# Filler matmuls that keep the TensorE clock up in the attention and gating pipeline of the first phase

A Trainium2 kernel in raw Bass, reviewed for correctness before it was run.

## The reference

~~~python
import numpy as np
import jax
import jax.numpy as jnp
def _softmax(x, axis=-1):
    return jax.nn.softmax(x, axis=axis)
def _gelu(x):
    return jax.nn.gelu(x, approximate=True)
def _silu(x):
    return jax.nn.silu(x)
def _sigmoid(x):
    return jax.nn.sigmoid(x)
def _layernorm(x, axis=-1, eps=1e-05):
    m = jnp.mean(x, axis=axis, keepdims=True)
    v = jnp.var(x, axis=axis, keepdims=True)
    return (x - m) / jnp.sqrt(v + eps)
def _scatter_add(tgt, idx, src, axis=0):
    return tgt.at[idx].add(src)
def _segment_sum(src, seg, n):
    return jax.ops.segment_sum(src, seg, n)
kernel_name = 'mk_flamingo_gated_d2_seqx_r4_4772d9'
def setup_inputs(seed: int=0):
    np.random.seed(seed)
    _w = jnp.asarray
    def _rec_inputs():
        import jax
        import jax.numpy as jnp
        _rk = jax.random.key(seed)
        x = -0.0003929 + 0.9999 * jax.random.normal(jax.random.fold_in(_rk, 1), (2, 1024, 256), jnp.float32)
        _lenS = 1024 - jax.random.randint(jax.random.fold_in(_rk, 7), (2,), 0, max(1, 1024 // 4) + 1, jnp.int32)
        _lenS2 = 64 - jax.random.randint(jax.random.fold_in(_rk, 8), (2,), 0, max(1, 64 // 4) + 1, jnp.int32)
        _ctx_1024P = jax.random.normal(jax.random.fold_in(_rk, 11), (2, 16, 256), jnp.float32)
        _ctx_1024c = jax.random.dirichlet(jax.random.fold_in(_rk, 511), 0.3 * jnp.ones((16,), jnp.float32), (2, 64))
        _ctx_1024t = jnp.einsum('bsk,bkd->bsd', _ctx_1024c, _ctx_1024P)
        _ctx_1024t = _ctx_1024t * jax.lax.rsqrt(jnp.mean(jnp.square(_ctx_1024t)) + 1e-12) * 0.953939
        ctx_1024 = 2.81802e-05 + 1.00001 * (_ctx_1024t + 0.3 * jax.random.normal(jax.random.fold_in(_rk, 611), (2, 64, 256), jnp.float32))
        _g = jax.random.normal(jax.random.fold_in(_rk, 9001), (2, 2), jnp.float32)
        _g = jnp.sign(_g) * jnp.maximum(jnp.abs(_g), 1.0) + (_g == 0) * 1.0
        g_xattn = _g[0]
        g_ffn = _g[1]
        return (x, ctx_1024, g_xattn, g_ffn)
    x, ctx_1024, g_xattn, g_ffn = _rec_inputs()
    def _L0_xattn_setup():
        import jax, jax.numpy as jnp
        import numpy as np
        B, S, C = (8, 512, 256)
        key = jax.random.key(seed)
        ks = jax.random.split(key, 9)
        scale = 1.0 / np.sqrt(C)
        return {'x1': jax.random.normal(ks[0], (B, S, C), jnp.float32), 'x2': jax.random.normal(ks[1], (B, S, C), jnp.float32), 'x3': jax.random.normal(ks[2], (B, S, C), jnp.float32), 'Wq': jax.random.normal(ks[3], (C, C), jnp.float32) * scale, 'bq': jax.random.normal(ks[4], (C,), jnp.float32) * scale, 'Wk': jax.random.normal(ks[5], (C, C), jnp.float32) * scale, 'bk': jax.random.normal(ks[6], (C,), jnp.float32) * scale, 'Wv': jax.random.normal(ks[7], (C, C), jnp.float32) * scale, 'bv': jax.random.normal(ks[8], (C,), jnp.float32) * scale}
    _L0_xattn_all = _L0_xattn_setup()
    _L0_xattn_in = {k: v for k, v in _L0_xattn_all.items() if k in ('Wq', 'bq', 'Wk', 'bk', 'Wv', 'bv')}
    del _L0_xattn_all
    def _L0_ffn_setup():
        import jax, jax.numpy as jnp
        import numpy as np
        B, S, D = (2, 1024, 256)
        H = 128
        E = 16
        K = 2
        key = jax.random.key(seed)
        k1, k2, k3, k4, k5 = jax.random.split(key, 5)
        scale = 0.02
        return {'hidden_states': jax.random.normal(k1, (B, S, D), jnp.float32), 'gate_w': jax.random.normal(k2, (D, E), jnp.float32) * scale, 'w1': jax.random.normal(k3, (E, D, H), jnp.float32) * scale, 'w3': jax.random.normal(k4, (E, D, H), jnp.float32) * scale, 'w2': jax.random.normal(k5, (E, H, D), jnp.float32) * scale}
    _L0_ffn_all = _L0_ffn_setup()
    _L0_ffn_in = {k: v for k, v in _L0_ffn_all.items() if k in ('gate_w', 'w1', 'w3', 'w2')}
    del _L0_ffn_all
    def _L1_xattn_setup():
        import jax, jax.numpy as jnp
        import numpy as np
        D1, D2, D3 = (256, 256, 256)
        key = jax.random.key(seed)
        k1, k2, kw, kb = jax.random.split(key, 4)
        x1 = jax.random.normal(k1, (8, 512, D1), dtype=jnp.float32)
        x2 = jax.random.normal(k2, (8, 512, D2), dtype=jnp.float32)
        bound = 1.0 / np.sqrt(D1 + D2)
        W = jax.random.uniform(kw, (D3, D1 + D2), minval=-bound, maxval=bound, dtype=jnp.float32)
        b = jax.random.uniform(kb, (D3,), minval=-bound, maxval=bound, dtype=jnp.float32)
        return {'x1': x1, 'x2': x2, 'W': W, 'b': b}
    _L1_xattn_all = _L1_xattn_setup()
    _L1_xattn_in = {k: v for k, v in _L1_xattn_all.items() if k in ('W', 'b')}
    del _L1_xattn_all
    def _L1_ffn_setup():
        import jax, jax.numpy as jnp
        import numpy as np
        D_IN, D_HID = (256, 1024)
        def _ternary(key, shape):
            return jax.random.randint(key, shape, -1, 2).astype(jnp.float32)
        def _tlin(x, w, s):
            return jnp.einsum('bsi,oi->bso', x, w) * s
        key = jax.random.key(seed)
        ks = jax.random.split(key, 12)
        inv = lambda fan: 1.0 / np.sqrt(fan).astype(np.float32)
        return {'x': jax.random.normal(ks[0], (4, 512, D_IN), dtype=jnp.float32), 'w1_w': _ternary(ks[1], (D_HID, D_IN)), 'w1_s': jax.random.uniform(ks[2], (D_HID,), dtype=jnp.float32) * inv(D_IN), 'w2_w': _ternary(ks[3], (D_HID, D_IN)), 'w2_s': jax.random.uniform(ks[4], (D_HID,), dtype=jnp.float32) * inv(D_IN), 'h1_w': _ternary(ks[5], (D_HID, D_HID)), 'h1_s': jax.random.uniform(ks[6], (D_HID,), dtype=jnp.float32) * inv(D_HID), 'h2_w': _ternary(ks[7], (D_HID, D_HID)), 'h2_s': jax.random.uniform(ks[8], (D_HID,), dtype=jnp.float32) * inv(D_HID), 'w3_w': _ternary(ks[9], (D_IN, D_HID)), 'w3_s': jax.random.uniform(ks[10], (D_IN,), dtype=jnp.float32) * inv(D_HID)}
    _L1_ffn_all = _L1_ffn_setup()
    _L1_ffn_in = {k: v for k, v in _L1_ffn_all.items() if k in ('w1_w', 'w1_s', 'w2_w', 'w2_s', 'h1_w', 'h1_s', 'h2_w', 'h2_s', 'w3_w', 'w3_s')}
    del _L1_ffn_all
    return {'x': x, 'ctx_1024': ctx_1024, 'g_xattn': g_xattn, 'g_ffn': g_ffn, 'L0_xattn_Wq': _L0_xattn_in['Wq'], 'L0_xattn_bq': _L0_xattn_in['bq'], 'L0_xattn_Wk': _L0_xattn_in['Wk'], 'L0_xattn_bk': _L0_xattn_in['bk'], 'L0_xattn_Wv': _L0_xattn_in['Wv'], 'L0_xattn_bv': _L0_xattn_in['bv'], 'L0_ffn_gate_w': _L0_ffn_in['gate_w'], 'L0_ffn_w1': _L0_ffn_in['w1'], 'L0_ffn_w3': _L0_ffn_in['w3'], 'L0_ffn_w2': _L0_ffn_in['w2'], 'L1_xattn_W': _L1_xattn_in['W'], 'L1_xattn_b': _L1_xattn_in['b'], 'L1_ffn_w1_w': _L1_ffn_in['w1_w'], 'L1_ffn_w1_s': _L1_ffn_in['w1_s'], 'L1_ffn_w2_w': _L1_ffn_in['w2_w'], 'L1_ffn_w2_s': _L1_ffn_in['w2_s'], 'L1_ffn_h1_w': _L1_ffn_in['h1_w'], 'L1_ffn_h1_s': _L1_ffn_in['h1_s'], 'L1_ffn_h2_w': _L1_ffn_in['h2_w'], 'L1_ffn_h2_s': _L1_ffn_in['h2_s'], 'L1_ffn_w3_w': _L1_ffn_in['w3_w'], 'L1_ffn_w3_s': _L1_ffn_in['w3_s']}
def reference(x, ctx_1024, g_xattn, g_ffn, L0_xattn_Wq, L0_xattn_bq, L0_xattn_Wk, L0_xattn_bk, L0_xattn_Wv, L0_xattn_bv, L0_ffn_gate_w, L0_ffn_w1, L0_ffn_w3, L0_ffn_w2, L1_xattn_W, L1_xattn_b, L1_ffn_w1_w, L1_ffn_w1_s, L1_ffn_w2_w, L1_ffn_w2_s, L1_ffn_h1_w, L1_ffn_h1_s, L1_ffn_h2_w, L1_ffn_h2_s, L1_ffn_w3_w, L1_ffn_w3_s):
    import jax
    import jax.numpy as jnp
    def _L0_xattn_ref(x1, x2, x3, Wq, bq, Wk, bk, Wv, bv):
        import jax, jax.numpy as jnp
        import numpy as np
        B, S, C = (8, 512, 256)
        q = jnp.einsum('bsc,dc->bsd', x1, Wq) + bq
        k = jnp.einsum('bsc,dc->bsd', x2, Wk) + bk
        v = jnp.einsum('bsc,dc->bsd', x3, Wv) + bv
        scores = jnp.einsum('bqd,bkd->bqk', q, k)
        attn = jax.nn.softmax(scores, axis=-1)
        return jnp.einsum('bqk,bkd->bqd', attn, v)
    def _L0_ffn_ref(hidden_states, gate_w, w1, w3, w2):
        import jax, jax.numpy as jnp
        import numpy as np
        B, S, D = (2, 1024, 256)
        H = 128
        E = 16
        K = 2
        b, s, d = hidden_states.shape
        x = hidden_states.reshape(-1, d)
        T = x.shape[0]
        scores = jax.nn.softmax(x @ gate_w, axis=-1)
        topk_w, topk_idx = jax.lax.top_k(scores, K)
        topk_w = topk_w / jnp.sum(topk_w, axis=-1, keepdims=True)
        comb = jnp.zeros((T, E), x.dtype).at[jnp.arange(T)[:, None], topk_idx].add(topk_w)
        h = jax.nn.silu(jnp.einsum('td,edh->teh', x, w1)) * jnp.einsum('td,edh->teh', x, w3)
        y = jnp.einsum('teh,ehd,te->td', h, w2, comb)
        return y.reshape(b, s, d) + hidden_states
    def _L1_xattn_ref(x1, x2, W, b):
        import jax, jax.numpy as jnp
        import numpy as np
        D1, D2, D3 = (256, 256, 256)
        d1 = x1.shape[-1]
        W1 = W[:, :d1]
        W2 = W[:, d1:]
        part1 = jnp.einsum('bld,ed->ble', x1, W1)
        part2 = jnp.einsum('bld,ed->be', x2, W2) / x2.shape[1]
        return part1 + part2[:, None, :] + b
    def _L1_ffn_ref(x, w1_w, w1_s, w2_w, w2_s, h1_w, h1_s, h2_w, h2_s, w3_w, w3_s):
        import jax, jax.numpy as jnp
        import numpy as np
        D_IN, D_HID = (256, 1024)
        def _ternary(key, shape):
            return jax.random.randint(key, shape, -1, 2).astype(jnp.float32)
        def _tlin(x, w, s):
            return jnp.einsum('bsi,oi->bso', x, w) * s
        h = jax.nn.silu(_tlin(x, w1_w, w1_s)) * _tlin(x, w2_w, w2_s)
        h = jax.nn.gelu(_tlin(h, h1_w, h1_s), approximate=False)
        h = jax.nn.gelu(_tlin(h, h2_w, h2_s), approximate=False)
        return _tlin(h, w3_w, w3_s)
    x = x + jnp.tanh(g_xattn[0]) * _L0_xattn_ref(_layernorm(x, axis=-1), ctx_1024, ctx_1024, L0_xattn_Wq, L0_xattn_bq, L0_xattn_Wk, L0_xattn_bk, L0_xattn_Wv, L0_xattn_bv)
    x = x + jnp.tanh(g_ffn[0]) * _L0_ffn_ref(_layernorm(x, axis=-1), L0_ffn_gate_w, L0_ffn_w1, L0_ffn_w3, L0_ffn_w2)
    x = x + jnp.tanh(g_xattn[1]) * _L1_xattn_ref(_layernorm(x, axis=-1), ctx_1024, L1_xattn_W, L1_xattn_b)
    x = x + jnp.tanh(g_ffn[1]) * _L1_ffn_ref(_layernorm(x, axis=-1), L1_ffn_w1_w, L1_ffn_w1_s, L1_ffn_w2_w, L1_ffn_w2_s, L1_ffn_h1_w, L1_ffn_h1_s, L1_ffn_h2_w, L1_ffn_h2_s, L1_ffn_w3_w, L1_ffn_w3_s)
    return x
_drawn_inputs = setup_inputs
def setup_inputs(seed=0):
    import zlib
    import numpy as np
    out = dict(_drawn_inputs(seed))
    spreads = {'g_ffn': (-1.0, 0.2)}
    factors = {}
    for name, (base, spread) in spreads.items():
        noise = np.random.default_rng([zlib.crc32(name.encode()), seed]).standard_normal(out[name].shape)
        drawn = base * np.exp(spread * noise) if base else spread * noise
        out[name] = jnp.asarray(drawn.astype(out[name].dtype))
    for name, factor in factors.items():
        out[name] = (out[name] * factor).astype(out[name].dtype)
    return out
~~~

## The kernel before

This version passed the check below.

Parts that the change does not touch are left out, as marked.

~~~python
from contextlib import ExitStack
import concourse.bass as bass
from concourse import mybir
F32 = mybir.dt.float32
F32R = mybir.dt.float32r
I32 = mybir.dt.int32
U32 = mybir.dt.uint32
F16 = mybir.dt.float16
ALU = mybir.AluOpType
ACT = mybir.ActivationFunctionType
AX = mybir.AxisListType
P = 128
D = 256
DK = D // P
T = 2048
NT = T // P
TG = 4
GN = TG * P
NG = NT // TG
NB = 2
KEYS = 64
E = 16
H = 128
TOPK = 2
F = 1024
FK = F // P
PANEL = 512
NPAN = FK + 2 * 2 * FK + DK * FK * P // PANEL
EXP_COLS = DK * 2 * H + D
EPS = 1e-5
NBLK = T * TOPK // P + E
LATE = 16
C_BQ, C_BK, C_S1, C_S2, C_H1, C_H2, C_N = 0, 2, 4, 12, 20, 28, 36
R_BV, R_B1, R_S3, R_G, R_N = 0, 256, 512, 768, 772
K_TRI, K_R = 0, P
K_B = K_R + P
K_E = K_B + NBLK
K_TOK = K_E + E
K_SEG = K_TOK + NT
K_N = K_SEG + E * NT
# ... lines 41 to 52 left out
def flamingo_kernel(nc, x, ctxT, cols, rows, wq, wkT, wvT, gate, experts, w1T, w2T, panels, consts, identity, out):
    with ExitStack() as ctx:
# ... lines 55 to 63 left out
        def psum(name):
            return ctx.enter_context(nc.psum_tensor(name, [P, 512], F32))
        def sem(name):
            return ctx.enter_context(nc.semaphore(name))
# ... lines 68 to 74 left out
        X, _ = place("X", [P, NT, D])
# ... lines 76 to 94 left out
        LN = 4
# ... lines 96 to 124 left out
        EH, EL = put("EH", [P, E * EXP_COLS], F32R), put("EL", [P, E * EXP_COLS], F32R)
# ... lines 126 to 137 left out
        QK = put("QK", [P, DK, P])
        qkrow = put("qkrow", [1, NB, TG, KEYS])
        V = put("V", [KEYS, NB, D])
        csum = put("csum", [P, DK * NB])
        xb = put("xb", [P, NG, TG, D])
        NES = 4
        ES = put("ES", [P, NES, EXP_COLS])
# ... lines 145 to 177 left out
        STAGES = 4
# ... lines 179 to 189 left out
        LG = TG * KEYS
# ... lines 191 to 221 left out
        xb_dram = nc.dram_tensor("xb_dram", (T, D), F32, kind="Internal").ap()
        ys_dram = nc.dram_tensor("ys_dram", (NBLK * P, D), F32, kind="Internal").ap()
        KEY_LOADS, OTHER_LOADS = 5, 6
        BODY = 8
# ... lines 226 to 733 left out
                if more:
                    low4(g + 1)
                for q in range(2):
                    eng.wait_ge(f_w3[q], g + 1)
                    ins = eng.tensor_tensor(outb[:, 2 * q:2 * q + 2, :], bank[4 + q][:, :].rearrange("p (t d) -> p t d", t=2),
                                            w3s[:, :].unsqueeze(1).to_broadcast([P, 2, D]), ALU.mult)
                    ins.then_inc(f_w3r, 1)
                    if not more:
                        half = slice(2 * q, 2 * q + 2)
                        eng.wait_ge(f_w3r, 2 * g + q + 2)
                        eng.tensor_tensor(outb[:, half, :], outb[:, half, :], X[:, g * TG + 2 * q:g * TG + 2 * q + 2, :],
                                          ALU.add).then_inc(f_out, 1)
                own.restart()
            x2(0)
            low3(0)
            x3(0)
            low4(0)
            own.restart()
            with eng.Fori(0, NG - 1) as g:
                ffn(g, True)
            ffn(NG - 1, False)
        @block.scalar
        def _(eng):
            own = Chain(eng, act_own)
            def norm(src, dst, which, g):
                normalise(eng, src, dst, which, g)
            done = [0]
            def split_high(n):
                for e in range(done[0], min(E, done[0] + n)):
                    eng.wait_ge(dma_exp[e % NES], 16 * (e // NES + 1))
                    eng.activation(EH[:, e * EXP_COLS:(e + 1) * EXP_COLS], ES[:, e % NES, :],
                                   ACT.Copy).then_inc(act_eh, 1)
                done[0] += n
            norm(tiles(0), lambda j: xa[:, 0, j, :], 0, 0)
            eng.wait_ge(pe_setup, 1)
            for d in range(DK):
                eng.activation(kT[:, d, :], bank[0][:, d * P:(d + 1) * P], ACT.Identity,
                               bias=colv[:, C_BK + d:C_BK + d + 1]).then_inc(act_setup, 1)
            def empty(dst, b, ready, n, done_sem):
                eng.wait_ge(ready, n)
                for k in range(DK):
                    ins = eng.activation(dst[:, k, :], bank[b + k][:, :], ACT.Copy)
                    ins.then_inc(done_sem, 1)
            for k in range(NG + 3):
                if k < NG:
                    empty(xaT, 0, pe_xaT, k + 1, act_xaT)
                if 1 <= k <= NG:
                    eng.wait_ge(pe_pT, k)
                    eng.activation(pT[:, :], bank[3][0:KEYS, :], ACT.Copy).then_inc(act_pT, 1)
                if 2 <= k < NG + 2:
                    norm(tiles(k - 2), lambda j: xb[:, k - 2, j, :], 1, k - 2)
                if k >= 3:
                    rows_ = lt[:, (k - 3) * TG:(k - 2) * TG, :]
                    eng.wait_ge(dve_lt, k - 2)
                    eng.activation(rows_, rows_, ACT.Exp).then_inc(act_lt, 1)
                split_high(1)
                if k + 1 < NG:
                    if k >= 1:
                        eng.wait_ge(pe_xaT, k)
                    norm(tiles(k + 1), lambda j: xa[:, (k + 1) % 2, j, :], 0, k + 1)
                if 2 <= k < NG + 2:
                    empty(xbT, 6, pe_xbT, k - 1, act_xbT)
                if k < NG:
                    eng.wait_ge(dve_s, k + 1)
                    eng.activation(pr[:, k % 2, :, :], pr[:, k % 2, :, :], ACT.Exp).then_inc(act_p, 1)
                if k == 0:
                    eng.wait_ge(pe_setup, 4)
                    eng.activation(tg[:, :], bank[6][:, D:D + 4], ACT.Tanh).then_inc(act_setup, 1)
                split_high({NG: 0, NG + 1: E}.get(k, 2))
            def high_x(i, b):
                eng.wait_ge(b_tx, i + 1)
                eng.activation(bxh[:, b, :, :].rearrange("p k n -> p (k n)"), bank[b][:, 0:DK * P],
                               ACT.Copy).then_inc(b_xh, 1)
            def silu(i, b):
                eng.wait_ge(b_gu, i + 1)
                eng.activation(bsg[:, b, :], bank[2 + b][:, 0:H], ACT.Silu).then_inc(b_si, 1)
            def high_h(i, b):
                eng.wait_ge(b_th, i + 1)
                eng.activation(bhh[:, b, :], bank[4 + b][:, 0:P], ACT.Copy).then_inc(b_hh, 1)
            def rows_out(i, b, c4):
                eng.wait_ge(b_y, i + 1)
                eng.wait_ge(dma_ys[c4 % 4], 16 * (i // 4) + 16 if isinstance(i, int) else 4 * (i - c4) + 16 * (c4 // 4) + 16)
                eng.activation(yb[:, c4 % 4, :], bank[6 + b][:, 0:D], ACT.Copy).then_inc(b_ye, 1)
            def round_panel(w, c):
                eng.wait_ge(dma_pan[c % STAGES], 16 * (w // STAGES) + 16 if isinstance(w, int)
                            else 4 * (w - c) + 16 * (c // STAGES) + 16)
                dst = panel_place(w) if isinstance(w, int) else Wr[:, bass.ds(w * PANEL, PANEL)]
                if isinstance(w, int) and w >= NPAN - LATE + 2:
                    eng.wait_ge(dve_pan, w - 1)
                hold(eng, w)
                eng.activation(dst, panel_stage(c), ACT.Copy).then_inc(act_pan, 1)
            def act_block(i, c):
                whole = isinstance(i, int)
                if not whole or i + 1 < NBLK:
                    high_x(i + 1, (c + 1) % 2)
                if not whole or i in range(NPAN):
                    round_panel(i, c)
                if not whole or 0 <= i < NBLK:
                    silu(i, c % 2)
                if not whole or 1 <= i <= NBLK:
                    high_h(i - 1, (c - 1) % 2)
                if not whole or 2 <= i <= NBLK + 1:
                    rows_out(i - 2, c % 2, c - 2)
            eng.activation(unused[:, :], ones[:, 0:1], ACT.Silu)
            blocks(eng, act_block, NBLK + 1)
            def norm3(g):
                norm(tiles(g), lambda j: xn[:, j, :], 2, g)
            def norm4(g):
                norm(tiles(g), lambda j: xn[:, j, :], 3, g)
            def high(g, ready, done_sem):
                eng.wait_ge(ready, g + 1)
                for k in range(DK):
                    eng.activation(xTh[:, k, :], bank[6 + k][:, :], ACT.Copy).then_inc(done_sem, 1)
            def ffn(g, more):
                g3 = 3 * g
                for m in range(FK + 1):
                    if m < FK:
                        eng.wait_ge(f_pe[m], g3 + 1)
                        if m < 3:
                            eng.wait_ge(f_hl[m + 5], g3 + 1)
                        else:
                            eng.wait_ge(f_hl[m - 3], g3 + 1 + 1)
                        eng.activation(sg[:, m % 3, :], bank[2 * (m % 2)][:, :], ACT.Silu,
                                       scale=colv[:, C_S1 + m:C_S1 + m + 1]).then_inc(f_act[m], 1)
                    if m > 0:
                        eng.wait_ge(f_h[m - 1], g + 1)
                        eng.activation(hA[0][:, m - 1, :], sg[:, (m - 1) % 3, :], ACT.Copy).then_inc(f_hh[m - 1], 1)
                for layer, c in ((1, C_H1), (2, C_H2)):
                    for m in range(FK):
                        eng.wait_ge(f_pe[m], g3 + (layer + 1))
                        if m < 3:
                            eng.wait_ge(f_hl[m + 5], g3 + layer + 1)
                        else:
                            eng.wait_ge(f_hl[m - 3], g3 + (layer + 1) + 1)
                        eng.activation(sg[:, (8 * layer + m) % 3, :], bank[m % 4][:, :], ACT.Gelu,
                                       scale=colv[:, c + m:c + m + 1]).then_inc(f_act[m], 1)
                        if more and layer == 1 and m == 3:
                            norm3(g + 1)
                        if more and layer == 1 and m == 7:
                            high(g + 1, n_T, n_h3)
                        if more and layer == 2 and m == 4:
                            norm4(g + 1)
                if more:
                    high(g + 1, n_T4, n_h4)
            norm3(0)
            high(0, n_T, n_h3)
            norm4(0)
            high(0, n_T4, n_h4)
            with eng.Fori(0, NG - 1) as g:
                ffn(g, True)
            ffn(NG - 1, False)
        @block.tensor
        def _(eng):
            mm = eng.matmul
            def three(dst, lhs, rhs, first, last):
                mm(dst, lhs[0], rhs[1], start=first, stop=False)
                mm(dst, lhs[1], rhs[0], start=False, stop=False)
                return mm(dst, lhs[0], rhs[0], start=False, stop=last)
            eng.wait_ge(dma_k, 16 * KEY_LOADS)
            eng.wait_ge(pool_const, 1)
            for d in range(DK):
                for k in range(DK):
                    ins = mm(bank[0][:, d * P:(d + 1) * P], WkT[:, k, d * P:(d + 1) * P], ctxTs[:, k, :],
                             start=k == 0, stop=k == DK - 1)
            ins.then_inc(pe_setup, 1)
            eng.wait_ge(act_setup, 2)
            for c in range(DK):
                for k in range(DK):
                    mm(bank[4][:, c * P:(c + 1) * P], Wq[:, k, c * P:(c + 1) * P], kT[:, k, :], start=k == 0, stop=k == DK - 1)
            for k in range(DK):
                ins = mm(bank[5][0:1, 0:P], colv[:, C_BQ + k:C_BQ + k + 1], kT[:, k, :], start=k == 0, stop=k == DK - 1)
            ins.then_inc(pe_setup, 1)
            def rest_of_setup():
                eng.wait_ge(dma_w, 16 * OTHER_LOADS)
                for b in range(NB):
                    dst = bank[7][0:KEYS, b * D:(b + 1) * D]
                    mm(dst, ones[:, 0:KEYS], rowv[:, R_BV:R_BV + D], start=True, stop=False)
                    for k in range(DK):
                        mm(dst, ctxTs[:, k, b * KEYS:(b + 1) * KEYS], WvT[:, k, :], start=False, stop=k == DK - 1)
                mm(bank[6][:, 0:D + 4], ones[:, :], rowv[:, R_S3:R_G + 4], start=True, stop=True).then_inc(pe_setup, 1)
                for b in range(NB):
                    dst = bank[3][:, b * D:(b + 1) * D]
                    mm(dst, ones[:, :], rowv[:, R_B1:R_B1 + D], start=True, stop=False)
                    for k in range(DK):
                        ins = mm(dst, cmean[:, k * NB + b, :], W2T[:, k, :], start=False, stop=k == DK - 1)
                ins.then_inc(pe_setup, 1)
            def transposes(src, b, which, g, sem_done):
                for j in range(TG):
                    eng.wait_ge(ln_done[which], TG * g + j + 1)
                    for k in range(DK):
                        ins = eng.transpose(bank[b + k][:, j * P:(j + 1) * P], src[:, j, k * P:(k + 1) * P], ident[:, :])
                ins.then_inc(sem_done, 1)
            def keep_clock(dst, n):
                for _ in range(n):
                    mm(dst[:, 0:P], ident[:, :], ident[:, :], start=True, stop=True)
            def scores(g):
                b = g // (NG // NB)
                eng.wait_ge(dve_s, g)
                if g >= 3:
                    eng.wait_ge(dve_lt, g - 2)
                keep_clock(bank[2], 0)
                eng.wait_ge(act_xaT, 2 * g + 2)
                mm(bank[2][:, 0:TG * KEYS], ones[:, :], qkrow[:, b, :, :].rearrange("p t n -> p (t n)"),
                   start=True, stop=False, skip_group_check=True)
                for j in range(TG):
                    for k in range(DK):
                        ins = mm(bank[2][:, j * KEYS:(j + 1) * KEYS], xaT[:, k, j * P:(j + 1) * P],
                                 QK[:, k, b * KEYS:(b + 1) * KEYS], start=False,
                                 stop=k == DK - 1, skip_group_check=True)
                ins.then_inc(pe_s, 1)
            def attend(g):
                b = g // (NG // NB)
                if g > 0:
                    eng.wait_ge(ln_var[1], g)
                keep_clock(bank[4], 0)
                eng.wait_ge(act_pT, g + 1)
                for j in range(TG):
                    ins = mm(bank[4 + j // 2][:, (j % 2) * D:(j % 2 + 1) * D], pT[:, j * P:(j + 1) * P], V[:, b, :],
                             start=True, stop=True)
                    if j % 2:
                        ins.then_inc(pe_o, 1)
            def logits(g):
                eng.wait_ge(dve_s, min(NG, g + 3))
                if g > 0:
                    eng.wait_ge(dve_lt, g)
                keep_clock(bank[4], 0)
                eng.wait_ge(act_xbT, 2 * g + 2)
                for j in range(TG):
                    for k in range(DK):
                        ins = mm(bank[2][:, LG + j * E:LG + (j + 1) * E], xbT[:, k, j * P:(j + 1) * P], gw[:, k, :],
                                 start=k == 0, stop=k == DK - 1)
                ins.then_inc(pe_lg, 1)
            for k in range(NG + 3):
                if k < NG:
                    transposes(xa[:, k % 2, :, :], 0, 0, k, pe_xaT)
                if k == 0:
                    eng.wait_ge(dve_setup, 2)
                if k == 1:
                    eng.wait_ge(dve_setup, 3)
                if 1 <= k <= NG:
                    eng.wait_ge(act_p, k)
                    for j in range(TG):
                        ins = eng.transpose(bank[3][0:KEYS, j * P:(j + 1) * P], pr[:, (k - 1) % 2, j, :], ident[:, :])
                    ins.then_inc(pe_pT, 1)
                if k >= 3:
                    logits(k - 3)
                if 1 <= k <= NG:
                    attend(k - 1)
                if k < NG:
                    scores(k)
                if k == 0:
                    rest_of_setup()
                if 2 <= k < NG + 2:
                    eng.wait_ge(act_xbT, 2 * (k - 2))
                    keep_clock(bank[6], 0)
                    transposes(xb[:, k - 2, :, :], 6, 1, k - 2, pe_xbT)
            eng.wait_ge(dve_both, NG)
            rhs = both[:, :, :].rearrange("p e t -> p (e t)")
            mm(bank[0][:, 0:E * NT], kc[:, K_TRI:K_TRI + P], rhs, start=True, stop=True)
            mm(bank[1][:, 0:E * NT], ones128[:, :], rhs, start=True, stop=True).then_inc(pe_rank, 1)
            for n in range(TOPK * NT):
                if n % NT == 0:
                    eng.wait_ge(dve_oh, n // NT + 1)
                ins = mm(bank[2][:, 0:NBLK], ohr[:, n, :], ohb[:, n // NT, n % NT, :], start=n == 0, stop=n == TOPK * NT - 1)
            ins.then_inc(pe_perm, 1)
            def load_offsets(i, c):
                _, values = nc.values_load_multi_w_load_instructions(
                    eoff[0:1, bass.ds(i, BODY + 2)], engines=(mybir.EngineType.PE,), min_val=0, max_val=(E - 1) * EXP_COLS,
                    skip_runtime_bounds_check_because="DVE has bounded them")
                offsets.clear()
                offsets.update({c - 2 + n: v for n, v in enumerate(values)})
            def x_columns(i, b, c4):
                eng.wait_ge(dma_xg[c4 % 4], 16 * (i // 4) + 16 if isinstance(i, int) else 4 * (i - c4) + 16 * (c4 // 4) + 16)
                if not isinstance(i, int) or i >= 2:
                    eng.wait_ge(b_xl, i - 1)
                for k in range(DK):
                    ins = eng.transpose(bank[b][:, k * P:(k + 1) * P], xg[:, c4 % 4, k * P:(k + 1) * P], ident[:, :])
                ins.then_inc(b_tx, 1)
            def gate_up(i, b, at_):
                eng.wait_ge(b_xl, i + 1)
                if not isinstance(i, int) or i >= 2:
                    eng.wait_ge(b_h, i - 1)
                for k in range(DK):
                    w = bass.ds(at_ + k * 2 * H, 2 * H)
                    ins = three(bank[2 + b][:, 0:2 * H], (bxh[:, b, k, :], bxl[:, b, k, :]), (EH[:, w], EL[:, w]),
                                k == 0, k == DK - 1)
                ins.then_inc(b_gu, 1)
            def h_columns(i, b):
                eng.wait_ge(b_h, i + 1)
                if not isinstance(i, int) or i >= 2:
                    eng.wait_ge(b_hl, i - 1)
                eng.transpose(bank[4 + b][:, 0:P], bh[:, b, :], ident[:, :]).then_inc(b_th, 1)
            def down(i, b, at_):
                eng.wait_ge(b_hl, i + 1)
                if not isinstance(i, int) or i >= 2:
                    eng.wait_ge(b_ye, i - 1)
                w = bass.ds(at_ + 2 * DK * H, D)
                three(bank[6 + b][:, 0:D], (bhh[:, b, :], bhl[:, b, :]), (EH[:, w], EL[:, w]), True, True).then_inc(b_y, 1)
            def pe_block(i, c):
                whole = isinstance(i, int)
                if not whole or i + 1 < NBLK:
                    x_columns(i + 1, (c + 1) % 2, c + 1)
                if not whole or 0 <= i < NBLK:
                    gate_up(i, c % 2, offsets[c])
                if not whole or 1 <= i <= NBLK:
                    h_columns(i - 1, (c - 1) % 2)
                if not whole or 2 <= i <= NBLK + 1:
                    down(i - 2, c % 2, offsets[c - 2])
            offsets = {}
            eng.wait_ge(dve_perm, 2)
            eng.wait_ge(pool_el, E)
            blocks(eng, pe_block, NBLK + 1, load_offsets)
            def T3(g):
                if not (isinstance(g, int) and g == 0):
                    eng.wait_ge(n_l4, g)
                transposes(xn, 6, 2, g, n_T)
            def part1(g):
                eng.wait_ge(n_l3, g + 1)
                for j in range(TG):
                    dst = bank[6 + j // 2][:, (j % 2) * D:(j % 2 + 1) * D]
                    for k in range(DK):
                        ins = three(dst, (xTh[:, k, j * P:(j + 1) * P], xTl[:, k, j * P:(j + 1) * P]),
                                    (W1h[:, k, :], W1l[:, k, :]), k == 0, k == DK - 1)
                    if j % 2:
                        ins.then_inc(n_p1, 1)
            def T4(g):
                transposes(xn, 6, 3, g, n_T4)
            def ffn(g, more, general):
                g3 = 3 * g
                panel = [0]
                def low_part(count):
                    w = panel[0]
                    panel[0] += 1
                    eng.wait_ge(lo_ready, g * NPAN + (w + 3))
                    return Wlo[:, w % 2, :]
                for m in range(FK):
                    if m >= 2:
                        eng.wait_ge(f_h[m - 2], g + 1)
                    elif m == 0:
                        eng.wait_ge(n_l4, g + 1)
                        eng.wait_ge(f_act[5], g3 + 1)
                    else:
                        eng.wait_ge(f_act[7], g3 + 1)
                    w = Wr[:, m * PANEL:(m + 1) * PANEL].rearrange("p (u k n) -> p u k n", u=2, k=DK)
                    lo = low_part(1).rearrange("p (u k n) -> p u k n", u=2, k=DK) if general else None
                    for u in range(2):
                        dst = bank[2 * (m % 2) + u][:, :]
                        for k in range(DK):
                            mm(dst, w[:, u, k, :], xTh[:, k, :], start=k == 0, stop=False)
                            ins = mm(dst, w[:, u, k, :], xTl[:, k, :], start=False, stop=k == DK - 1 and not general)
                            if general:
                                ins = mm(dst, lo[:, u, k, :], xTh[:, k, :], start=False, stop=k == DK - 1)
                    ins.then_inc(f_pe[m], 1)
                    if general:
                        eng.wait_ge(f_pe[m], g3 + 1)
                        eng.sem_inc(lo_used, 1)
                for layer, h in ((1, hA), (2, hB)):
                    if layer == 2:
                        eng.wait_ge(pool_late, LATE)
                    for m in range(FK):
                        if m < 4:
                            if layer == 1:
                                eng.wait_ge(f_h[6 + m // 2], g + 1)
                            else:
                                eng.wait_ge(f_act[m + 4], g3 + 2 + 1)
                        else:
                            eng.wait_ge(f_act[m - 4], g3 + (layer + 1) + 1)
                        for q in range(2):
                            lo = low_part(1).rearrange("p (k n) -> p k n", k=4) if general else None
                            for kk in range(4):
                                k = 4 * q + kk
                                base = ((2 * layer - 1) * FK + 2 * m + q) * PANEL + kk * P
                                if m == 0:
                                    eng.wait_ge(f_hl[k], g3 + layer + 1)
                                mm(bank[m % 4][:, :], Wr[:, base:base + P], h[0][:, k, :], start=k == 0, stop=False)
                                ins = mm(bank[m % 4][:, :], Wr[:, base:base + P], h[1][:, k, :], start=False,
                                         stop=k == FK - 1 and not general)
                                if general:
                                    ins = mm(bank[m % 4][:, :], lo[:, kk, :], h[0][:, k, :], start=False, stop=k == FK - 1)
                            if general and q == 0:
                                ins.then_inc(lo_used, 1)
                        ins.then_inc(f_pe[m], 1)
                        if general:
                            eng.wait_ge(f_pe[m], g3 + (layer + 1))
                            eng.sem_inc(lo_used, 1)
                        if more and layer == 1 and m == 6:
                            T3(g + 1)
                        if more and layer == 2 and m == 1:
                            part1(g + 1)
                        if more and layer == 2 and m == 6:
                            T4(g + 1)
                eng.wait_ge(f_w3r, 2 * g + 1)
                base = 5 * FK * PANEL
                if not general:
                    for j, chunks in ((0, range(FK - 1)), (2, range(FK - 1)), (0, [FK - 1]), (1, range(FK)),
                                      (2, [FK - 1]), (3, range(FK))):
                        for k in chunks:
                            if j == 0:
                                eng.wait_ge(f_hl[k], g3 + 3 + 1)
                            w = Wr[:, base + k * D:base + (k + 1) * D]
                            dst = bank[4 + j // 2][:, (j % 2) * D:(j % 2 + 1) * D]
                            mm(dst, hA[0][:, k, j * P:(j + 1) * P], w, start=k == 0, stop=False)
                            ins = mm(dst, hA[1][:, k, j * P:(j + 1) * P], w, start=False, stop=k == FK - 1)
                        if j % 2:
                            ins.then_inc(f_w3[j // 2], 1)
                else:
                    for k in range(FK):
                        if k % 2 == 0:
                            lo = low_part(1).rearrange("p (k n) -> p k n", k=2)
                        eng.wait_ge(f_hl[k], g3 + 3 + 1)
                        w = Wr[:, base + k * D:base + (k + 1) * D]
                        for j in range(TG):
                            dst = bank[4 + j // 2][:, (j % 2) * D:(j % 2 + 1) * D]
                            mm(dst, hA[0][:, k, j * P:(j + 1) * P], w, start=k == 0 and j % 2 == 0, stop=False,
                               skip_group_check=True)
                            mm(dst, hA[1][:, k, j * P:(j + 1) * P], w, start=False, stop=False, skip_group_check=True)
                            ins = mm(dst, hA[0][:, k, j * P:(j + 1) * P], lo[:, k % 2, :], start=False, stop=k == FK - 1,
                                     skip_group_check=True)
                            if k == FK - 1 and j % 2:
                                ins.then_inc(f_w3[j // 2], 1)
                        if k % 2 and k < FK - 1:
                            ins.then_inc(lo_used, 1)
                    eng.wait_ge(f_w3[1], g + 1)
                    eng.sem_inc(lo_used, 1)
            eng.wait_ge(b_ye, NBLK)
            eng.wait_ge(ln_var[2], 1)
            keep_clock(bank[6], 7)
            T3(0)
            keep_clock(bank[0], 8)
            part1(0)
            keep_clock(bank[0], 20)
            T4(0)
            keep_clock(bank[0], 10)
            eng.wait_ge(act_pan, NPAN)
            eng.wait_ge(pool_flag, 1)
            general_flag = eng.value_load(flag[0:1, 0:1], min_val=0, max_val=1)
            with eng.If(general_flag == 1):
                with eng.Fori(0, NG - 1) as g:
                    ffn(g, True, True)
                ffn(NG - 1, False, True)
            with eng.Else():
                with eng.Fori(0, NG - 1) as g:
                    ffn(g, True, False)
                ffn(NG - 1, False, False)
def kernel(**inputs):
    import numpy as np
    import concourse.bacc as bacc
    from concourse import mybir as mb
    from concourse.bass_utils import run_bass_kernel_spmd
    v = {k: np.asarray(a) for k, a in inputs.items()}
    con = np.ascontiguousarray
    def vec(a):
        return con(a.reshape(-1, P).T)
    def row(a):
        return a.reshape(1, -1)
# ... lines 1189 to 1214 left out
    arrays["consts"] = np.concatenate([
        (r[:, None] < r[None, :]) - 1, np.tile(r, (P, 1)), np.tile(np.arange(NBLK) * P, (P, 1)), np.tile(np.arange(E), (P, 1)),
        np.arange(NT)[None, :] * P + r[:, None], np.tile(seg, (P, 1))], 1).astype(np.float32)
# ... lines 1218 to 1220 left out
    args = [nc.dram_tensor(k, a.shape, mb.dt.from_np(a.dtype), kind="ExternalInput").ap() for k, a in arrays.items()]
    out = nc.dram_tensor("out", (T, D), F32, kind="ExternalOutput").ap()
# ... lines 1223 to 1226 left out
~~~

## The change

The first phase (`for k in range(NG + 3)`) leaves TensorE idle while it waits for ScalarE and VectorE, and idle time lets the PE clock fall back to its slow rate. The change turns four existing `keep_clock` calls from zero to four dummy identity matmuls each, in `scores`, `attend`, `logits` and before the `xb` transposes. Each call sits between the waits that free a bank and the wait for the next operands. The dummy results land in columns 0:128 of a bank that real matmuls rewrite later, so the outputs should not change.

~~~diff
--- before.py
+++ after.py
@@ -930,9 +930,9 @@
                 b = g // (NG // NB)
                 eng.wait_ge(dve_s, g)
                 if g >= 3:
                     eng.wait_ge(dve_lt, g - 2)
-                keep_clock(bank[2], 0)
+                keep_clock(bank[2], 4)
                 eng.wait_ge(act_xaT, 2 * g + 2)
                 mm(bank[2][:, 0:TG * KEYS], ones[:, :], qkrow[:, b, :, :].rearrange("p t n -> p (t n)"),
                    start=True, stop=False, skip_group_check=True)
                 for j in range(TG):
@@ -944,9 +944,9 @@
             def attend(g):
                 b = g // (NG // NB)
                 if g > 0:
                     eng.wait_ge(ln_var[1], g)
-                keep_clock(bank[4], 0)
+                keep_clock(bank[4], 4)
                 eng.wait_ge(act_pT, g + 1)
                 for j in range(TG):
                     ins = mm(bank[4 + j // 2][:, (j % 2) * D:(j % 2 + 1) * D], pT[:, j * P:(j + 1) * P], V[:, b, :],
                              start=True, stop=True)
@@ -955,9 +955,9 @@
             def logits(g):
                 eng.wait_ge(dve_s, min(NG, g + 3))
                 if g > 0:
                     eng.wait_ge(dve_lt, g)
-                keep_clock(bank[4], 0)
+                keep_clock(bank[4], 4)
                 eng.wait_ge(act_xbT, 2 * g + 2)
                 for j in range(TG):
                     for k in range(DK):
                         ins = mm(bank[2][:, LG + j * E:LG + (j + 1) * E], xbT[:, k, j * P:(j + 1) * P], gw[:, k, :],
@@ -984,9 +984,9 @@
                 if k == 0:
                     rest_of_setup()
                 if 2 <= k < NG + 2:
                     eng.wait_ge(act_xbT, 2 * (k - 2))
-                    keep_clock(bank[6], 0)
+                    keep_clock(bank[6], 4)
                     transposes(xb[:, k - 2, :, :], 6, 1, k - 2, pe_xbT)
             eng.wait_ge(dve_both, NG)
             rhs = both[:, :, :].rearrange("p e t -> p (e t)")
             mm(bank[0][:, 0:E * NT], kc[:, K_TRI:K_TRI + P], rhs, start=True, stop=True)
~~~

## The check

The check is the build for the chip, then a run in the instruction-level simulator with its race detector on. The run must end, and the outputs must be finite and agree with the reference within bounds. The ways it can end:

A. it passes
B. a data race: two accesses to the same memory (SBUF, PSUM or DRAM) that nothing orders, a PSUM bank conflict among them
C. a semaphore race: a wait that different increments can meet, or an increment or clear that is not ordered with a wait and can change what the wait sees
D. deadlock or hang: instructions wait on each other for ever, whether the build finds the cycle, the simulator stops, or the run times out
E. NaN or inf turns up in an output or on the way
F. wrong values: finite, but they differ from the reference by more than the check allows
G. a read of memory that was never written or still holds another tile's data, or an access out of bounds
H. the build refuses the kernel: no space, an operand or instruction that the hardware rules do not allow, or a check of the builder such as low-precision accumulation
I. the chip stops the program with an error

## The review, before the run

`keep_clock(dst, n)` now issues real writes: `mm(dst[:, 0:P], ident[:, :], ident[:, :], start=True, stop=True)`. With n = 0 these calls touched nothing, so the old pass says nothing about their ordering. NG = 4 and k runs 0..6. `ident` was already read by the transposes at k = 0, and the same helper with positive counts runs later in the kernel, so operands and shapes are legal.

**bank[2] in `scores(g)`.** VectorE reads it for scores and for logits. `eng.wait_ge(dve_s, g)` covers scores(g-1). At g = 3 `eng.wait_ge(dve_lt, g - 2)` covers logits(0), issued earlier in that trip. Both come before the fillers. The real group then restarts with `start=True`. Safe.

**bank[6] before the xb transposes.** For k >= 3, `act_xbT >= 2*(k-2)` means ScalarE has emptied both banks of group k-3. At k = 2 that wait is 0, and bank[6] last held the setup row. The tanh read precedes ScalarE's group-2 norm, which PE has already awaited through `ln_done[0]`. For VectorE's setup reads, PE has passed `dve_setup >= 3`, and `attend(1)` in the same trip has passed `ln_var[1] >= 1`. Likely safe.

**bank[4] in `attend(g)`.** For g > 0, `eng.wait_ge(ln_var[1], g)` stands before the fillers; it says group g-1 has been folded into X and its variance taken. For g = 0, `dve_setup >= 3` covers the QK copy of bank[4]. Safe.

**bank[4] in `logits(g)`.** This deserves the least trust. Its waits, `dve_s` and `dve_lt`, are what bank[2] needs for the logits matmuls. The fillers go to bank[4], which holds the output of the last `attend`. The wait that frees bank[4], `ln_var[1]`, comes only in the later `attend(k-1)`, and that call does not exist for k > NG.

- k = 3: bank[4] holds attend(1). PE has `dve_s >= 3`, but not `ln_var[1] >= 2`.
- k = 4: bank[4] holds attend(2). PE has `dve_s >= 4` and `dve_lt >= 1`, but not `ln_var[1] >= 3`.
- k = 5: bank[4] holds attend(3), issued at k = 4 after logits(1). `dve_s >= min(4, 5) = 4` was already met for scores(3), which precedes attend(3). `dve_lt >= 2` reports logits(1), also issued before attend(3). The `ln_done[1] >= 12` wait in the xb[2] transposes needs only group 2.
- k = 6: `dve_lt >= 3` reports logits(2), one trip later, so attend(3) has very probably been read.

Trips 3 and 4 are therefore safe only if VectorE reads attend(k-2) before it finishes scores(k-1). Trip 5 is safe only if VectorE reads attend(3) before it evacuates logits(1). The VectorE loop is not shown. TensorE issues logits before attend, so a consumer working in arrival order takes logits(1) first. Nothing then orders the residual read of bank[4] against the k = 5 fillers. Before the change the next bank[4] writers were `attend`, behind its `ln_var` wait, and phases far later.

The Trainium skill's PSUM page says a TensorE write and a VectorE read on the same bank and quadrant collide even at disjoint columns. Here columns 0:128 are also live data, so a late read would return identity values in the residual.

**Counts.** `keep_clock` attaches no increment and adds no wait, so semaphore totals and deadlock behaviour are unchanged.

**Accumulation bits.** Each filler's `start=True` clears bank bits, but no group is open in bank[2], bank[4] or bank[6] at those points. `attend` and `logits` open their groups with a fresh start.

**Numerics.** If ordering holds, every filler value is overwritten or never read.

The one suspicion no visible line closes is the `logits` filler. A VectorE order of residual, then logits, then scores would make it safe.

Chances: A 0.41, B 0.52, C 0.01, D 0.01, E 0.01, F 0.02, G 0.01, H 0.01, I 0.00.

Forecast: B

## The result

The version failed with a data race.

~~~text
PsumBankConflict: PSUM bank conflict (core 0): PE WRITE(bank4) and the earlier DVE READ(bank4) both use PSUM bank 4, partitions 0-31, and nothing orders them: the earlier instruction is DVE instruction #140 and engine PE is only synchronized with DVE instructions through #138. Two engines may not access one 2048-byte PSUM bank within the same 32-partition quadrant at the same time, reads included and whether or not their bytes overlap (here partitions 0-127 on DVE and 0-127 on PE): the bank is one single-ported RAM per partition and the hardware does not arbitrate. On trn2 the NEFF runs to completion and NRT reports TRAINIUM_NC_ERROR_TYPE_PSUM_COLLISION (NRT_EXEC_COMPLETED_WITH_ERR, code 1004), a colliding read can return corrupted data and a colliding Activation or DVE write is mostly dropped; measured for every pairing of a PE write, an Activation read or write and a DVE read or write in one block, clean across quadrants and across banks. Order the two with a semaphore wait, or put them on different banks. (neuron-cc's scheduler fences such pairs, in a pass concourse does not run; Tile serializes the accesses to each PSUM bank.)
Prior Instruction I-1912 : DVE TensorScalarPtr wait:S[pe_o]>=7 out=[dt.float32@X_54_set+3328:[[4096, 128], [1, 256]]] in=[dt.float32@bank4_set+256:[[512, 128], [1, 256]], dt.float32@coef_108_set+1:[[4, 128], [1, 1]], dt.float32@X_54_set+3328:[[4096, 128], [1, 256]]] op0=AluOpType.mult reverse0=False op1=AluOpType.add reverse1=False apply_transpose=False is_tensor_scalar_addr=False is_scalar_tensor_tensor=True is_tensor_tensor_scan=False negate_second_output=False  update:S[dve_own]++1
Current Instruction I-4025 :  PE Matmult wait:S[dve_lt]>=2 out=[dt.float32@bank4_set:[[512, 128], [1, 128]]] in=[dt.float32@ident_64_set:[[128, 128], [1, 128]], dt.float32@ident_64_set:[[128, 128], [1, 128]]] start_tensor_calc=True stop_tensor_calc=True tile_size=(128, 128) tile_position=(0, 0) 
~~~

## The repair

A later version passed the same check. Against the failing version:

~~~diff
--- before.py
+++ after.py
@@ -950,19 +950,19 @@
                 for j in range(TG):
                     ins = mm(bank[4 + j // 2][:, (j % 2) * D:(j % 2 + 1) * D], pT[:, j * P:(j + 1) * P], V[:, b, :],
                              start=True, stop=True)
                     if j % 2:
                         ins.then_inc(pe_o, 1)
             def logits(g):
                 eng.wait_ge(dve_s, min(NG, g + 3))
                 if g > 0:
                     eng.wait_ge(dve_lt, g)
-                keep_clock(bank[4], 4)
+                keep_clock(bank[2], 4)
                 eng.wait_ge(act_xbT, 2 * g + 2)
                 for j in range(TG):
                     for k in range(DK):
                         ins = mm(bank[2][:, LG + j * E:LG + (j + 1) * E], xbT[:, k, j * P:(j + 1) * P], gw[:, k, :],
                                  start=k == 0, stop=k == DK - 1)
                 ins.then_inc(pe_lg, 1)
             for k in range(NG + 3):
                 if k < NG:
                     transposes(xa[:, k % 2, :, :], 0, 0, k, pe_xaT)
~~~

## Why

**The fault.** `logits(g)` begins with `eng.wait_ge(dve_s, min(NG, g + 3))` and, for g > 0, `eng.wait_ge(dve_lt, g)`. Its real matmuls write bank[2], at `bank[2][:, LG + j * E:LG + (j + 1) * E]`, and those waits are the ones that free bank[2]. The failing version then issues `keep_clock(bank[4], 4)`. Each filler is `mm(dst[:, 0:P], ident[:, :], ident[:, :], start=True, stop=True)`, a TensorE write into bank 4. With count 0 the bank argument had no effect.

**Which trips the message names.** The current instruction carries `wait:S[dve_lt]>=2` and multiplies `ident` by `ident` into bank 4, columns 0:128. That is the `logits(2)` filler, issued at k = 5.

The prior instruction carries `wait:S[pe_o]>=7`. `attend` increments `pe_o` twice per group, at j = 1 and j = 3, so 7 is the first half of `attend(3)`, the half in bank 4. Its X offset is 3328 = 13 × 256, which is tile 13 = 3·TG + 1. It is the residual add for group 3, j = 1, reading columns 256:512 of bank 4.

**Order of events.** At k = 4 TensorE issues `logits(1)`, then `attend(3)`, then the xb[2] transposes. At k = 5 there is no `attend` and no `scores`, so `logits(2)` comes next. Before its fillers TensorE knows the following:
- `dve_s >= 4`, which `attend(3)` does not affect.
- `dve_lt >= 2`, which by count covers the logits of groups 0 and 1. Both were issued before `attend(3)`.
- `ln_done[1]` for xb group 2 only.

None of these reports the group-3 residual read. The tool says the same: TensorE is synchronised with VectorE only through #138, and the read is #140. The next wait that bears on group 3 is `ln_done[1]` in the xb[3] transposes, which follow `logits(2)` in that trip.

The bytes of the named pair are disjoint (0:128 against 256:512). The conflict is over the bank.

**The repair.** Its one changed line makes the filler `keep_clock(bank[2], 4)`. The two waits above it then guard the bank being written:
- k = 3: `dve_s >= 3` covers scores 0 to 2, and no logits have been written yet.
- k = 4: `dve_s >= 4` and `dve_lt >= 1`.
- k = 5: `dve_s >= 4` and `dve_lt >= 2`.
- k = 6: `dve_s >= 4` and `dve_lt >= 3`.

Every earlier result in bank 2 has been taken by then. No accumulation group is open there, and the real logits groups open with `start=k == 0`. Inside this loop bank 4 is then written by `attend` alone: its matmuls, and its fillers, which for g > 0 stand behind the `ln_var[1]` wait. This removes the unordered access rather than hiding it from the detector, and the repaired version passed.

The fillers in `scores`, in `attend` and before the xb transposes are unchanged in the passing version. They have nothing to do with the failure.

**Not settled.** The VectorE program of this phase is left out, so what #138 and #139 are is not shown. The logits fillers at k = 3 and k = 4 also wrote bank 4 without a visible guard, but no conflict was reported for them first. A hidden order of VectorE work may have covered them. Whether the fillers make the kernel faster is shown by no run.

## On a chip

It could do harm on a chip: the Trainium skill's PSUM page says a TensorE write and a VectorE read that meet on one bank and quadrant raise `PSUM_COLLISION` (status 1004), even at disjoint columns, and can corrupt the read, here the residual added into X. The code puts no order between the two, but whether they overlap in time on a real run is not shown.

## The review in hindsight

The review was right and named the line and the trip. The deciding step was to match waits to banks: "Its waits, `dve_s` and `dve_lt`, are what bank[2] needs for the logits matmuls. The fillers go to bank[4]". It then counted trip 5 and found that `dve_lt >= 2` reports `logits(1)`, issued before `attend(3)`. The k = 5 filler against the read of `attend(3)` is the pair in the tool message.

It left k = 6 at "very probably been read", resting on `dve_lt >= 3`. A stronger line was in view. At k = 5 the xb[3] transposes wait for `ln_done[1]` up to 16, and group 3's norm on `tiles(k - 2)` seems to work on X, which the residual add writes; `tiles` itself is not shown. That would have closed trip 6, as far as these names show their meaning.

Its remark that a late read would return identity values fits a read that takes in columns 0:128, as the j = 0 tile's would. The reported read is of columns 256:512, where only the bank clash applies.

## What to carry to other kernels

When filler work gets a nonzero count, treat each filler as a real writer of its bank and find the wait that frees that very bank. A wait placed just above it may guard another bank. Walk the drain trips of a software pipeline separately, because a wait inside a stage that no longer runs there protects nothing. Between two engines, check ordering by PSUM bank and quadrant, not by bytes: the pair in this run touched disjoint columns.
